# A change to a kernel

A Trainium2 kernel in Tile for eight cores. Each change is traced through the code before it is run; then its result is given, and at the end why.

## The inputs

From the reference program:

~~~python
kernel_name = 'mk_recurrent_d2_jaxref_r8_7eacc9'
~~~

The reference program's inputs, by name, type and shape, before any split over the cores:

~~~text
L0_attn_x: bfloat16 [4, 512, 128]
L0_attn_Wq: bfloat16 [128, 128]
L0_attn_Wk: bfloat16 [128, 128]
L0_attn_Wv: bfloat16 [128, 128]
L0_attn_Wo: bfloat16 [128, 128]
L0_attn_bo: bfloat16 [128]
L0_attn_wk_comp: bfloat16 [16]
L0_attn_wv_comp: bfloat16 [16]
L0_attn_pe: bfloat16 [16, 128]
L0_attn_Wg: bfloat16 [128, 3]
L0_attn_bg: bfloat16 [3]
L0_ffn_W1: bfloat16 [8, 128, 512]
L0_ffn_b1: bfloat16 [8, 512]
L0_ffn_W2: bfloat16 [8, 512, 128]
L0_ffn_b2: bfloat16 [8, 128]
L0_ffn_Wr: bfloat16 [128, 8]
L0_ffn_br: bfloat16 [8]
L1_attn_ln_w: bfloat16 [128]
L1_attn_ln_b: bfloat16 [128]
L1_attn_W_qkv: bfloat16 [128, 384]
L1_attn_b_qkv: bfloat16 [384]
L1_attn_W_proj: bfloat16 [128, 128]
L1_attn_b_proj: bfloat16 [128]
L1_ffn_gate_w: bfloat16 [128, 8]
L1_ffn_gate_b: bfloat16 [8]
L1_ffn_w1: bfloat16 [8, 128, 512]
L1_ffn_b1: bfloat16 [8, 512]
L1_ffn_w2: bfloat16 [8, 512, 128]
L1_ffn_b2: bfloat16 [8, 128]
~~~

## The kernel

This version passes the check below. Parts that the changes do not touch are left out, as marked.

~~~python
import contextlib
import functools
import ml_dtypes
import numpy as np
import concourse.bass as bass
import concourse.tile as tile
from concourse import mybir
from concourse.libnrt import (
    PhysicalAddress,
    get_dma_mask_from_physical,
    logical_to_physical_core_id,
)
F32 = mybir.dt.float32
BF = mybir.dt.bfloat16
U32 = mybir.dt.uint32
AF = mybir.ActivationFunctionType
ALU = mybir.AluOpType
AX = mybir.AxisListType
BIG = 1.0e30
SCALE = float(1.0 / np.sqrt(8.0))
EPS = 1e-5
GROUPS = [list(range(8))]
ACT_SET = 6
def input_shard_spec():
    return {"L0_attn_x": (("core_a", "core_b"), None, None)}
def _bf(a):
    return np.ascontiguousarray(a.astype(ml_dtypes.bfloat16))
@functools.cache
def _tables():
    inv = 1.0 / 10000.0 ** (np.arange(4, dtype=np.float32) * 2.0 / 8)
# ... lines 31 to 33 left out
    for half in range(2):
        pos = np.concatenate([(1 - half) * 256 + np.arange(256), half * 256 + np.arange(256)])
        ang = pos[:, None].astype(np.float32) * inv[None, :]
        C, S = np.cos(ang), np.sin(ang)
        cs.append(np.concatenate([C.T[f_of_d], S.T[f_of_d]], axis=1))
        r = np.arange(32)[:, None]
        mk = np.zeros((32, 8, 96), np.float32)
        kk = np.arange(64)[None, :]
        n = np.arange(32)[None, :]
        for j in range(8):
            ok = (kk <= r + 32) & (kk > r)
# ... lines 45 to 49 left out
        mask.append(np.tile(mk.reshape(32, 768), (4, 1)))
        stab.append(half * 256 + 32 * np.arange(8)[None, :] + (d % 32)[:, None])
    ang = np.arange(512)[:, None].astype(np.float32) * inv[None, :]
    trig = np.concatenate([np.cos(ang), np.sin(ang)], axis=1).reshape(4, 128, 8).transpose(1, 0, 2)
    ident = np.eye(128, dtype=np.float32)
# ... lines 55 to 58 left out
    A = np.zeros((128, 4, 112), np.float32)
    for i in range(4):
        for j in range(4):
            A[32 * i + 3 * j + 0, j, 0:64] = 1
            A[32 * i + 3 * j + 1, j, 64:96] = 1
            A[32 * i + 3 * j + 2, j, 96:112] = 1
    c4 = np.arange(4)[None, :]
    hm = (((d % 32) // 8)[:, None] == c4).astype(np.float32)
    em = ((d % 32)[:, None] == (8 * c4 + 8) % 32).astype(np.float32)
    fm = (f_of_d[:, None] == c4).astype(np.float32)
    ind = ((d // 16)[:, None] == np.arange(8)[None, :]).astype(np.float32)
    ind16 = (d[:, None] == (d % 16)[None, :]).astype(np.float32)
    com_a = np.concatenate([ident, ind16, hm, fm, ind, trig.reshape(128, 32)], axis=1)
    com_b = np.concatenate([rep, A.reshape(128, 448)], axis=1)
    cneg = np.tile((-1e-30 * (np.arange(8) + 1))[None, :], (128, 1))
    iota8 = np.tile(np.arange(8)[None, :], (128, 1))
    kk16 = np.tile((np.arange(16) % 8)[None, :], (128, 1))
    com_f32 = np.concatenate([cneg, iota8, kk16, hm, em, ident[:, 0:8]], axis=1)
    half_f32 = np.stack([np.concatenate([com_f32, t], axis=1) for t in stab]).astype(np.float32)
    return _bf(np.stack(cs)), _bf(np.stack(mask)), half_f32, _bf(com_a), _bf(com_b)
def _ranks(arm):
    base = arm.logical - arm.logical % 8
    phys = [logical_to_physical_core_id(base + q, arm.node_id_4, trn_type="TRN2") for q in range(8)]
    return arm.logical % 8, phys
def _target(arm, rank):
    me, phys = _ranks(arm)
    pa = PhysicalAddress.from_phys(phys[rank], node_id=arm.node_id_4)
    return dict(
        pid=pa.pnc,
        routing_id=pa.rid,
        dma_engine_mask=get_dma_mask_from_physical(int(arm) % 128, phys[rank]),
    )
def kernel(tc, ins, outs):
    nc = tc.nc
    out = outs[0]
    v, sc, g, te = nc.vector, nc.scalar, nc.gpsimd, nc.tensor
    cs_np, mask_np, half_f32_np, com_a_np, com_b_np = _tables()
    t_cs = nc.inline_tensor(cs_np, name="t_cs")
    t_mask = nc.inline_tensor(mask_np, name="t_mask")
    t_half_f32 = nc.inline_tensor(half_f32_np, name="t_half_f32")
    t_com_a = nc.inline_tensor(com_a_np, name="t_com_a")
    t_com_b = nc.inline_tensor(com_b_np, name="t_com_b")
    pid = nc.partition_id()
    half = pid % 2
    sb_cm = tc.sbuf_pool(name="sb", bufs=1)
    with sb_cm as sb:
        cnt = [0]
        pools = {}
        def T(shape, dt=BF, name=None):
            cnt[0] += 1
            return sb.tile(list(shape), dt, name=f"{name or 't'}_{cnt[0]}")
        def psum(tag):
            def alloc(shape, dt=F32):
                cnt[0] += 1
                return pools[tag].tile(list(shape), dt, name=f"{tag}_{cnt[0]}", tag=tag)
            return alloc
        PS, PF, ACC = psum("ps"), psum("pf"), psum("acc")
        EP, RP, OX, FB = psum("ep"), psum("rp"), psum("ox"), psum("ff")
        def mm(o, l, r, start, stop, chk=False):
            return te.matmul(o, l, r, start=start, stop=stop, skip_group_check=not chk)
        x_in = ins["L0_attn_x"]
        xr = T([128, 4, 128], BF, "x")
        nc.sync.dma_start(out=xr[:], in_=x_in[0, :, :].rearrange("(t p) d -> p t d", p=128))
        com = T([128, 304], BF, "com")
        sc.dma_start(out=com[:], in_=t_com_a[:, :])
        sc.add_instruction(
            mybir.InstLoadActFuncSet(
                name=nc.get_next_instruction_name(), act_func_set_id=ACT_SET, ins=[], outs=[]
            )
        )
        ident = com[:, 0:128]
        ind16 = com[:, 128:256]
        hm = com[:, 256:260]
        fm = com[:, 260:264]
        ind = com[:, 264:272]
        trig = com[:, 272:304].rearrange("p (t f) -> p t f", t=4)
        W3 = T([128, 384], BF, "W3")
        nc.sync.dma_start(out=W3[:, 128:256], in_=ins["L0_attn_Wk"][:, :])
        nc.sync.dma_start(out=W3[:, 0:128], in_=ins["L0_attn_Wq"][:, :])
        cst = T([128, 1024], BF, "cst")
        nc.sync.dma_start(out=cst[:], in_=t_cs[bass.ds(half, 1), :, :].squeeze(0))
        Ct, St = cst[:, 0:512], cst[:, 512:1024]
        hf = T([128, 56], F32, "hf")
        nc.sync.dma_start(out=hf[:], in_=t_half_f32[bass.ds(half, 1), :, :].squeeze(0))
        cneg, iota8, kk16 = hf[:, 0:8], hf[:, 8:16], hf[:, 16:32]
        hm32, em32, id8, spos = hf[:, 32:36], hf[:, 36:40], hf[:, 40:48], hf[:, 48:56]
        sc.dma_start(out=W3[:, 256:384], in_=ins["L0_attn_Wv"][:, :])
        W1s, W2s = [], []
        for L in range(2):
            W1s.append(T([128, 8, 512], BF, f"w1_{L}"))
            W2s.append(T([128, 8, 4, 128], BF, f"w2_{L}"))
        def load_w(L, n1, n2):
            for hh in range(2):
                es = slice(4 * hh, 4 * hh + 4)
                nc.sync.dma_start(out=W1s[L][:, es, :], in_=ins[n1][es, :, :].rearrange("e p h -> p e h"))
            for hh in range(2):
                es = slice(4 * hh, 4 * hh + 4)
                nc.sync.dma_start(
                    out=W2s[L][:, es, :, :], in_=ins[n2][es, :, :].rearrange("e (p c) d -> p e c d", c=4)
                )
        wkv = T([128, 2], BF, "wkv")
        v.memset(wkv[:], 0.0)
        pe = T([128, 128], BF, "pe")
        v.memset(pe[:], 0.0)
        rowb = T([128, 400], BF, "rowb")
        v.memset(rowb[:], 0.0)
        b1t = T([128, 8, 4], BF, "b1t")
        b1p = T([128, 512], BF, "b1p")
        v.memset(b1p[:], 0.0)
        g.dma_start(out=wkv[0:16, 0:1], in_=ins["L0_attn_wk_comp"][:].unsqueeze(1))
        g.dma_start(out=wkv[0:16, 1:2], in_=ins["L0_attn_wv_comp"][:].unsqueeze(1))
        Wgr = T([128, 11], BF, "Wgr")
        g.dma_start(out=Wgr[:, 0:3], in_=ins["L0_attn_Wg"][:, :])
        g.dma_start(out=Wgr[:, 3:11], in_=ins["L0_ffn_Wr"][:, :])
        g.dma_start(out=rowb[0:1, 0:3], in_=ins["L0_attn_bg"][:].unsqueeze(0))
        g.dma_start(out=rowb[0:1, 3:11], in_=ins["L0_ffn_br"][:].unsqueeze(0))
        g.dma_start(out=pe[0:16, :], in_=ins["L0_attn_pe"][:, :])
        g.dma_start(out=b1p[0:8, :], in_=ins["L0_ffn_b1"][:, :])
        comb = T([128, 576], BF, "comb")
        nc.sync.dma_start(out=comb[:], in_=t_com_b[:, :])
        rep = comb[:, 0:128]
        Aseg = comb[:, 128:576].rearrange("p (j k) -> p j k", j=4)
        msk2 = T([128, 8, 112], BF, "msk2")
        nc.sync.dma_start(
            out=msk2[:, :, 0:96],
            in_=t_mask[bass.ds(half, 1), :, :].squeeze(0).rearrange("p (j k) -> p j k", j=8),
        )
        load_w(0, "L0_ffn_W1", "L0_ffn_W2")
        nc.sync.dma_start(out=b1t[:], in_=ins["L0_ffn_b1"].rearrange("e (p c) -> p e c", c=4))
        b2pad = T([128, 128], BF, "b2pad")
        g.memset(b2pad[:], 0.0)
        g.dma_start(out=b2pad[0:8, :], in_=ins["L0_ffn_b2"][:, :])
        g.dma_start(out=rowb[0:1, 16:144], in_=ins["L0_attn_bo"][:].unsqueeze(0))
        Wo = T([128, 128], BF, "Wo")
        nc.sync.dma_start(out=Wo[:], in_=ins["L0_attn_Wo"][:, :])
        xo = T([128, 2, 128], BF, "xo")
        nc.sync.dma_start(
            out=xo[:],
            in_=x_in[0, bass.ds(half * 256, 256), :].rearrange("(t p) d -> p t d", p=128),
        )
        Wqkv = T([128, 384], BF, "Wqkv")
        nc.sync.dma_start(out=Wqkv[:], in_=ins["L1_attn_W_qkv"][:, :])
        load_w(1, "L1_ffn_w1", "L1_ffn_w2")
        Wp = T([128, 128], BF, "Wp")
        nc.sync.dma_start(out=Wp[:], in_=ins["L1_attn_W_proj"][:, :])
        lnwb = T([128, 2], BF, "lnwb")
        bqk = T([128, 2], BF, "bqk")
        bv = T([1, 128], BF, "bv")
        gw = T([128, 8], BF, "gw")
        gb = T([128, 8], BF, "gb")
        b1o = T([128, 512], BF, "b1o")
        b2o = T([128, 128], BF, "b2o")
        onerow = ident[:, 0:1].to_broadcast([128, 128])
        rwp = T([128, 2, 128], BF, "rwp")
        v.memset(rwp[:], 0.0)
        xcs = T([128, 128], BF, "xcs")
        v.memset(xcs[:], 0.0)
        wvp = T([128, 128], BF, "wvp")
        v.memset(wvp[:], 0.0)
        Vw = T([64, 8, 16, 9], BF, "Vw")
        v.memset(Vw[:, :, :, 8:9], 1.0)
        Vcs = T([128, 16, 18], BF, "Vcs")
        v.memset(Vcs[:], 0.0)
        v.memset(Vcs[64:96, :, 8:9], 1.0)
        v.memset(Vcs[96:128, :, 17:18], 1.0)
        negm0 = [T([128, 4, 32], BF, "negm0") for _ in range(2)]
        for t in range(2):
            v.memset(negm0[t][:], 0.0)
        V1 = T([128, 4, 16, 9], BF, "V1")
        negm1 = T([128, 2, 4, 4, 32], BF, "negm1")
        wpad = T([128, 2, 128], BF, "wpad")
        every = [T([128, 7, 128], BF, "every") for _ in range(2)]
        for t in range(2):
            v.memset(every[t][:], 0.0)
        zoth = T([128, 256], BF, "zoth")
        cc_cm = tc.collective(
            replica_groups=GROUPS, shared_outs=[zoth[:], every[0][:], every[1][:]], sems=3
        )
        cc = cc_cm.__enter__()
        def rsqrt(var, rows, scale=1.0, bias=EPS, sgn=-0.5, name="rs"):
            l = T([128, rows], F32, name + "l")
            bt = T([128, 1], F32, name + "b")
            v.memset(bt[:], bias)
            sc.activation(l[:], var, AF.Ln, scale=scale, bias=bt[:])
            r = T([128, rows], F32, name)
            sc.activation(r[:], l[:], AF.Exp, scale=sgn)
            return r, l
        W3s = T([128, 256], BF, "W3s")
        w3p = W3[:, 0:256].rearrange("p (a two) -> p a two", two=2)
        w3sp = W3s[:].rearrange("p (a two) -> p a two", two=2)
        w1a, w2a = W1s[0], W2s[0]
        w1v = w1a[:].rearrange("p e (q c) -> p e q c", c=4)
        Wl = T([128, 384], BF, "Wl")
        bcol = T([128, 2], F32, "bcol")
        bqm = T([128, 4], F32, "bqm")
        x1 = T([128, 2, 128], F32, "x1")
        xnT = T([128, 512], BF, "xnT")
        def l0():
            mv = T([128, 4, 2], F32, "mv")
            xn = T([128, 4, 128], BF, "xn")
            for t in range(4):
                st6 = T([128, 6], F32, "st6")
                v.bn_stats(st6[:], xr[:, t, :])
                v.bn_aggr(mv[:, t, :], st6[:])
            rstd, _ = rsqrt(mv[:, :, 1], 4, name="rstd0")
            v.tensor_scalar(w3sp[:, :, 0], w3p[:, :, 1], -1.0, None, ALU.mult)
            v.tensor_copy(w3sp[:, :, 1], w3p[:, :, 0])
            wcx = PS([128, 2])
            mm(wcx[:], ind16, wkv[:], True, True)
            wblk = T([128, 2, 8], F32, "wblk")
            v.tensor_tensor(
                wblk[:],
                ind.unsqueeze(1).to_broadcast([128, 2, 8]),
                wcx[:].unsqueeze(2).to_broadcast([128, 2, 8]),
                ALU.mult,
            )
            for t in range(4):
                v.tensor_scalar(
                    xn[:, t, :], xr[:, t, :], mv[:, t, 0:1], rstd[:, t : t + 1], ALU.subtract, ALU.mult
                )
            RT = T([128, 4, 72], BF, "RT")
            v.tensor_tensor(
                RT[:, :, 0:64].rearrange("p t (f b) -> p t f b", f=8),
# ... lines 282 to 297 left out
            G = T([128, 8, 4, 8], BF, "G")
# ... lines 299 to 337 left out
            kcs = T([128, 48], BF, "kcs")
            v.tensor_scalar(kcs[:, 0:32], ckf[:], pecs[:], None, ALU.add)
            qsb = T([128, 1], BF, "qsb")
            v.tensor_copy(qsb[:], qsum[:])
# ... lines 342 to 347 left out
            im8 = T([128, 8], F32, "im8")
            v.max(im8[:], imps[:])
            ix8 = T([128, 8], U32, "ix8")
            v.max_index(ix8[:], im8[:], imps[:])
# ... lines 352 to 354 left out
            qT = T([128, 256], BF, "qT")
            v.tensor_tensor(qT[:], q12[:, 0, :], q12[:, 1, :], ALU.add)
            qk_s = T([128, 2, 512], BF, "k12")
            pos = T([128, 2, 8], F32, "pos")
            v.scalar_tensor_tensor(
# ... lines 360 to 363 left out
                ALU.mult,
                ALU.add,
            )
            v.tensor_tensor(qk_s[:, 0, :], kps[:, 0, :], Ct, ALU.mult)
            v.tensor_tensor(qk_s[:, 1, :], kps[:, 1, :], St, ALU.mult)
            kT = T([128, 512], BF, "kT")
            v.tensor_tensor(kT[:], qk_s[:, 0, :], qk_s[:, 1, :], ALU.add)
            kall = T([128, 8, 112], BF, "kall")
            hT = T([128, 8, 4, 256], BF, "hT0")
# ... lines 373 to 378 left out
            for i in range(2):
                idx = g.value_load(ix8[0:1, i : i + 1], min_val=0, max_val=31)
                cols.append((idx * 16 + (1 - half) * 256) % 512)
            g.tensor_scalar(qbd[:, :, 3, :], qv, hm32[:, 3:4], None, ALU.mult)
            for i in range(2):
                g.tensor_copy(
# ... lines 385 to 403 left out
            g.memset(wpad[:], 0.0)
            def ups(*chunks, on="A", pool=None):
                for ch in chunks:
                    e, c2 = divmod(ch, 2)
# ... lines 408 to 421 left out
                    for k in range(2):
# ... lines 423 to 425 left out
                        else:
                            v.tensor_scalar(ho[:, k, :], hp[:, k, :], bias, 0.0, ALU.add, ALU.max)
            sc.activation(kall[:, :, 64:96], kcs[:, 0:32].unsqueeze(1).to_broadcast([128, 8, 32]), AF.Copy)
            ups(0, 1)
            for c in range(1, 3):
                sc.activation(qbd[:, :, c, :], qv, AF.Copy, scale=hm32[:, c : c + 1])
            v.tensor_tensor(
                msk2[:, :, 96:112],
# ... lines 434 to 438 left out
            v.tensor_copy(kall[:, :, 32:64], kT[:, 256:512].rearrange("p (j k) -> p j k", j=8))
            v.tensor_scalar(qbd[:, :, 0, :], qv, hm32[:, 0:1], None, ALU.mult)
            def down(t, eh, pool):
                yp = pool([128, 4, 128])
# ... lines 443 to 459 left out
            def vproj0(hh):
                vp = ACC([64, 4, 128])
                for k in range(4):
                    j = 4 * hh + k
                    mm(vp[:, k, :], xnT[:, 224 + 32 * j : 288 + 32 * j], W3[:, 256:384], True, True)
                sc.activation(
                    Vw[:, 4 * hh : 4 * hh + 4, :, 0:8],
                    vp[:].rearrange("p j (h d) -> p j h d", h=16),
                    AF.Copy,
                )
# ... lines 470 to 486 left out
            def rmax(t, i):
                v.tensor_reduce(
                    R4[t][:, i, :, :],
                    rps[t][i][:].rearrange("p j (s k) -> p j s k", k=16),
                    AX.X,
                    ALU.max,
                )
            def mneg(t):
                R = R4[t]
                M3 = T([128, 4, 4, 3], F32, "M3")
                v.tensor_reduce(M3[:, :, :, 0:1], R[:, :, :, 0:4], AX.X, ALU.max)
                v.tensor_reduce(M3[:, :, :, 1:2], R[:, :, :, 4:6], AX.X, ALU.max)
                v.tensor_copy(M3[:, :, :, 2:3], R[:, :, :, 6:7])
                v.tensor_scalar(
# ... lines 501 to 503 left out
                    -1.0,
                    ALU.max,
                    ALU.mult,
                )
            def ntr(t):
                nTp = ACC([128, 128], BF)
                te.transpose(nTp[:], negm0[t][:].rearrange("p i r -> p (i r)"), ident)
                return nTp
            def ncopy(nTp):
                nT = T([128, 128], BF, "nT")
                v.tensor_copy(nT[:], nTp[:])
                return nT
# ... lines 516 to 532 left out
            def l0_exp(t, tps):
                PT = T([112, 4, 4, 4, 32], BF, "PT")
                for i in range(4):
                    sc.activation(
                        PT[:, i, :, :, :].rearrange("p c j q -> p j c q"),
                        tps[i][:].rearrange("p j (c q) -> p j c q", c=4),
                        AF.Exp,
                        scale=SCALE,
                    )
                return PT
# ... lines 543 to 572 left out
            def l0_norm(t, ow, ocs):
                den = T([128, 3, 16], F32, "den")
                ocv = ocs[:].rearrange("p h (s k) -> p s h k", s=2)
                v.tensor_scalar(den[:, 0:2, :], ocv[:, :, :, 8], 1e-30, None, ALU.max)
                v.tensor_scalar(den[:, 2, :], ow[:, :, 8], 1e-30, None, ALU.max)
                v.reciprocal(den[:], den[:])
                v.tensor_tensor(
# ... lines 580 to 592 left out
            def l0_add(o3):
                o01 = T([128, 128], BF, "o01")
                fl = o3[:].rearrange("p s h d -> p s (h d)")
                v.tensor_tensor(o01[:], fl[:, 0], fl[:, 1], ALU.add)
                v.tensor_tensor(o01[:], o01[:], fl[:, 2], ALU.add)
                return o01
            def l0_proj(t, o01):
                oTp = PS([128, 128], BF)
                te.transpose(oTp[:], o01[:], ident)
                v.tensor_copy(oT[:, 128 * t : 128 * t + 128], oTp[:])
                s0 = PS([128, 128])
                mm(s0[:], onerow, rowb[:, 16:144], True, False)
                mm(s0[:], oT[:, 128 * t : 128 * t + 128], Wo[:], False, True)
                return s0
            ups(2, pool=ACC)
            sr = T([128, 2, 8], F32, "sr")
            v.tensor_tensor(sr[:], lgs[:, :, 3:11], cneg.unsqueeze(1).to_broadcast([128, 2, 8]), ALU.max)
            glg = T([128, 2, 3], F32, "glg")
            v.tensor_copy(glg[:], lgs[:, :, 0:3])
            m8 = T([128, 2, 8], F32, "m8")
            for t in range(2):
                v.max(m8[:, t, :], sr[:, t, :])
            gmx = T([128, 2], F32, "gmx")
            v.reduce_max(gmx[:], glg[:], axis=AX.X)
# ... lines 617 to 624 left out
            rex = T([128, 2, 8], F32, "rex")
            sc.activation(rex[:], rd[:], AF.Exp)
            gex = T([128, 2, 3], F32, "gex")
            sc.activation(gex[:], glg[:], AF.Exp)
            vcp = ACC([128, 128])
            mm(vcp[:], xcs[:], W3[:, 256:384], True, False)
# ... lines 631 to 634 left out
            vproj0(1)
            ups(3, 4, 5)
            mneg(0)
            v.tensor_tensor(rex[:], rex[:], rmask[:], ALU.mult)
# ... lines 639 to 644 left out
            for i in range(1, 4):
                rmax(1, i)
            ups(6, 7, 8, 9, 10)
            mneg(1)
            rsum = T([128, 2], F32, "rsum")
# ... lines 650 to 657 left out
            down(0, 0, ACC)
            ups(11)
            tps0 = l0_sc(0, nT0)
            nTp1 = ntr(1)
# ... lines 662 to 667 left out
            v.tensor_copy(rwT[:], rwTp[:])
            ups(14, 15, on="D")
            ups(12, 13)
            tps1 = l0_sc(1, nT1)
            PT1 = l0_exp(1, tps1)
# ... lines 673 to 683 left out
            g.tensor_copy(lnw32[:], lnwb[:, 0:1])
            g.tensor_scalar(Wl[:], Wqkv[:], lnw32[:], None, ALU.mult)
            y0 = ACC([128, 2, 128])
            for t in range(2):
                mm(y0[:, t, :], rwT[:, 128 * t : 128 * t + 128], b2pad[:], t == 0, False)
            for e4 in range(2):
                for t in range(2):
                    for e in range(4 * e4, 4 * e4 + 4):
                        mm(y0[:, t, :], ident, ys0[:, t, e, :], False, e == 7)
            e1 = T([128, 2, 128], F32, "g0e")
            yc = T([128, 2, 128], F32, "g0y")
            v.tensor_scalar(yc[:], y0[:], -40.0, None, ALU.max)
            sc.activation(e1[:], yc[:], AF.Exp, scale=-1.0)
            sc.activation(e1[:], e1[:], AF.Ln, bias=1.0)
            sc.activation(e1[:], e1[:], AF.Exp, scale=-1.0)
            s0_1 = l0_proj(1, o01_1)
            bcp = PF([128, 2])
# ... lines 701 to 703 left out
            mm(bvp[:], lnwb[:, 1:2], Wqkv[:, 256:384], True, True)
            v.tensor_tensor(bcol[:], bcp[:], bqk[:], ALU.add)
            v.tensor_scalar(bqm[:], hm32, bcol[:, 0:1], None, ALU.mult)
            v.tensor_tensor(rowb[0:1, 272:400], bvp[:], bv[:], ALU.add)
            g0 = T([128, 2, 128], F32, "g0g")
            v.tensor_tensor(g0[:], e1[:], y0[:], ALU.mult)
            for t, s0 in ((0, s0_0), (1, s0_1)):
                tmp = T([128, 128], F32, "tmp")
                v.tensor_tensor(tmp[:], g0[:, t, :], s0[:], ALU.mult)
                v.tensor_tensor(x1[:, t, :], tmp[:], xo[:, t, :], ALU.add)
        def l1():
            mv1 = T([128, 2, 2], F32, "mv1")
            for t in range(2):
                st6 = T([128, 6], F32, "st6b")
                v.bn_stats(st6[:], x1[:, t, :])
                v.bn_aggr(mv1[:, t, :], st6[:])
            rs, lrs = rsqrt(mv1[:, :, 1], 2, scale=1.0 + EPS, bias=EPS * EPS, name="rs1")
            rstd1, _ = rsqrt(mv1[:, :, 1], 2, name="rstd1")
            irs = T([128, 2], F32, "irs")
            sc.activation(irs[:], lrs[:], AF.Exp, scale=0.5)
            ir2 = T([128, 2], F32, "ir2")
            v.tensor_tensor(ir2[:], irs[:], rstd1[:], ALU.mult)
            zn = T([128, 2, 128], BF, "zn")
            z = T([128, 2, 128], F32, "z")
            for t in range(2):
                v.tensor_scalar(zn[:, t, :], x1[:, t, :], mv1[:, t, 0:1], rs[:, t : t + 1], ALU.subtract, ALU.mult)
            zTp = RP([128, 256], BF)
            for t in range(2):
# ... lines 732 to 734 left out
            for t in range(2):
                g.tensor_scalar(z[:, t, :], x1[:, t, :], mv1[:, t, 0:1], rstd1[:, t : t + 1], ALU.subtract, ALU.mult)
            for arm in tc.SwitchCoreId([mybir.EngineType.Pool], n=256):
                me, _ = _ranks(arm)
                cc.remote_dma(zoth[:], zT[:], remote_sem=cc.sems[0], **_target(arm, me ^ 1))
                cc.wait_inc(cc.sems[0], 16, acquire=[zoth[:]])
            lp = RP([128, 2, 8])
            for t in range(2):
                mm(lp[:, t, :], zT[:, 128 * t : 128 * t + 128], gw[:], True, True)
            qp1 = FB([128, 256])
            mm(qp1[:], Wl[:, 0:128], zT[:], True, True)
            qb1 = T([128, 4, 256], BF, "qb1")
            def qmask(c):
                sc.activation(
                    qb1[:, c, :], qp1[:], AF.Identity, bias=bqm[:, c : c + 1], scale=hm32[:, c : c + 1]
                )
            k1 = T([128, 512], BF, "k1")
            k1x = T([128, 4, 512], BF, "k1x")
            def kproj(src, o):
                kp_ = (RP if o else EP)([128, 256])
                mm(kp_[:], Wl[:, 128:256], src, True, True)
                sc.activation(k1[:, 256 * o : 256 * o + 256], kp_[:], AF.Identity, bias=bcol[:, 1:2])
                ks = slice(256 * o, 256 * o + 256)
                for c in range(4):
                    g.tensor_scalar(
                        k1x[:, c, ks], k1[:, ks], hm32[:, c : c + 1], em32[:, c : c + 1], ALU.mult, ALU.add
                    )
            def vproj(src, o):
                vp_ = EP([128, 2, 128])
                for t in range(2):
                    mm(vp_[:, t, :], src[:, 128 * t : 128 * t + 128], Wl[:, 256:384], True, False)
                    mm(vp_[:, t, :], onerow, rowb[:, 272:400], False, True)
                return vp_
            def vproj_ev(vp_, o):
                sc.activation(
                    V1[:, 2 * o : 2 * o + 2, :, 0:8], vp_[:].rearrange("p t (h d) -> p t h d", h=16), AF.Copy
                )
            lg = T([128, 2, 8], F32, "lg")
            for t in range(2):
                v.scalar_tensor_tensor(lg[:, t, :], lp[:, t, :], ir2[:, t : t + 1], gb[:], ALU.mult, ALU.add)
            n8 = T([128, 2, 8], F32, "n8")
            i8 = T([128, 2, 8], U32, "i8")
            for t in range(2):
                v.max(n8[:, t, :], lg[:, t, :])
                v.max_index(i8[:, t, :], n8[:, t, :], lg[:, t, :])
            ld = T([128, 2, 8], F32, "ld")
            v.tensor_tensor(ld[:], lg[:], n8[:, :, 0:1].to_broadcast([128, 2, 8]), ALU.subtract)
            qmask(0)
            kproj(zT[:], 0)
            lex = T([128, 2, 8], F32, "lex")
            sc.activation(lex[:], ld[:], AF.Exp)
            d2 = T([128, 2], F32, "d2")
            v.tensor_tensor(d2[:], n8[:, :, 1], n8[:, :, 0], ALU.subtract)
            p2 = T([128, 2], F32, "p2")
            sc.activation(p2[:], d2[:], AF.Exp)
            lsum = T([128, 2], F32, "lsum")
            v.reduce_sum(lsum[:], lex[:], axis=AX.X)
            v.reciprocal(lsum[:], lsum[:])
            i2f = T([128, 2, 2], F32, "i2f")
            v.tensor_copy(i2f[:], i8[:, :, 0:2])
            dif = T([128, 2], F32, "dif")
            v.scalar_tensor_tensor(dif[:], p2[:], 0.0, i2f[:, :, 1], ALU.is_gt, ALU.mult)
            v.tensor_tensor(dif[:], dif[:], i2f[:, :, 0], ALU.max)
            v.tensor_tensor(lsum[:], lsum[:], ir2[:], ALU.mult)
            oh = wpad[:, :, 32:40]
            v.tensor_tensor(
                oh,
                iota8.unsqueeze(1).to_broadcast([128, 2, 8]),
                dif[:].unsqueeze(2).to_broadcast([128, 2, 8]),
                ALU.is_equal,
            )
            v.tensor_tensor(lex[:], lex[:], lsum[:].unsqueeze(2).to_broadcast([128, 2, 8]), ALU.mult)
            v.tensor_tensor(wpad[:, :, 0:8], lex[:], oh, ALU.mult)
            vproj_ev(vproj(zT[:], 0), 0)
            ox = OX([128, 512])
            for _ in range(4):
                mm(ox[:], ident, xnT[:], True, True)
            qmask(1)
            qmask(2)
            kproj(zoth[:], 1)
            vp1 = vproj(zoth[:], 1)
            wTp = RP([128, 256], BF)
            for t in range(2):
                te.transpose(wTp[:, 128 * t : 128 * t + 128], wpad[:, t, :], ident)
            wT = T([128, 256], BF, "wT")
            sc.activation(wT[:], wTp[:], AF.Copy)
            vproj_ev(vp1, 1)
            qmask(3)
            trq = ox[:, 288:416]
            os_ = [ox[:, 144 * t : 144 * t + 144].rearrange("p (h k) -> p h k", h=16) for t in range(2)]
            res = [T([128, 128], BF, "res") for _ in range(2)]
            w1, w2 = W1s[1], W2s[1]
            w1v1 = w1[:].rearrange("p e (q c) -> p e q c", c=4)
            b1ov = b1o[:].rearrange("p (q c) -> p q c", c=4)
            hT1 = T([128, 4, 256], BF, "hT1")
            ys = T([128, 2, 8, 128], BF, "ys")
            us = [(t, c) for t in range(2) for c in range(4)]
            rps, qxs, PTs1, hps, ysr = {}, {}, {}, {}, {}
            def R(u, i):
                t, c = us[u]
                P = slice(32 * i, 32 * i + 32)
                rps[u, i] = RP([128, 512])[:]
                mm(rps[u, i], qb1[P, c, 128 * t : 128 * t + 128], k1[P, :], True, True)
            def r(u, i):
                t, c = us[u]
                row = (8 * c + 8) % 32
                with nc.allow_low_precision(reason="softmax shift"):
                    v.tensor_reduce(negm1[:, t, c, i, row : row + 1], rps[u, i], AX.X, ALU.max, negate=True)
            def TR(u):
                t, c = us[u]
                mm(trq, negm1[:, t, c].rearrange("p i r -> p (i r)"), ident, True, True)
            def QX(u):
                t, c = us[u]
                qx = T([128, 128], BF, "qx")
                v.tensor_tensor(qx[:], trq, qb1[:, c, 128 * t : 128 * t + 128], ALU.add)
                qxs[u] = qx
            def E(u, k):
                t, c = us[u]
                if k == 0:
                    PTs1[u] = T([128, 4, 4, 128], BF, "PT1")
                PT, qx = PTs1[u], qxs[u]
                for i in (2 * k, 2 * k + 1):
                    tp = EP([128, 512])
                    P = slice(32 * i, 32 * i + 32)
                    for kt in range(4):
                        ks = slice(128 * kt, 128 * kt + 128)
                        mm(tp[:, ks], k1x[P, c, ks], qx[P, :], kt == 0, kt == 3)
                    sc.activation(
                        PT[:, i, :, :], tp[:].rearrange("p (a q) -> p a q", a=4), AF.Exp, scale=SCALE
                    )
            def V(u, i0=0, i1=4):
                t, c = us[u]
                for i in range(i0, i1):
                    h = 4 * i + c
                    for kt in range(4):
                        mm(os_[t][:, h, :], PTs1[u][:, i, kt, :], V1[:, kt, h, :], kt == 0, kt == 3)
            def up(n):
                c2, k, part = n // 4, (n // 2) % 2, n % 2
                c = 2 * c2 + k
                if n % 4 == 0:
                    hps[0] = FB([128, 2, 256])
                hp = hps[0]
                for e in range(4 * part, 4 * part + 4):
                    mm(hp[:, k, :], w1v1[:, e, :, c], xe1[:, e, :], e == 0 and k == 0, False)
                if part:
                    mm(hp[:, k, :], b1ov[:, :, c], wT[:], False, True)
                if n % 4 == 3:
                    sc.activation(hT1[:, 2 * c2 : 2 * c2 + 2, :], hp[:], AF.Relu)
            def down(n):
                t, e, part = (n // 2) % 2, 4 * (n // 4), n % 2
                if part == 0:
                    ysr[0] = FB([128, 4, 128])
                yp = ysr[0]
                for c in range(2 * part, 2 * part + 2):
                    mm(yp[:], hT1[:, c, 128 * t : 128 * t + 128], w2[:, e : e + 4, c, :], c == 0, c == 3)
                if part:
                    yr = T([128, 4, 128], BF, "ysr")
                    sc.activation(yr[:], yp[:], AF.Copy)
                    g.tensor_tensor(
                        ys[:, t, e : e + 4, :],
                        yr[:],
                        oh[:, t, e : e + 4].unsqueeze(2).to_broadcast([128, 4, 128]),
                        ALU.mult,
                    )
            def ysum(y1, part):
                if part == 0:
                    for t in range(2):
                        mm(y1[:, t, :], wT[:, 128 * t : 128 * t + 128], b2o[:], t == 0, False)
                for t in range(2):
                    for e in range(4 * part, 4 * part + 4):
                        mm(y1[:, t, :], ident, ys[:, t, e, :], False, e == 7)
            def out_norm(t):
                o = os_[t]
                rc = T([128, 16], F32, "rc")
                v.reciprocal(rc[:], o[:, :, 8])
                on = T([128, 128], BF, "on")
                v.tensor_tensor(
                    on[:].rearrange("p (h d) -> p h d", h=16),
                    o[:, :, 0:8],
                    rc[:].unsqueeze(2).to_broadcast([128, 16, 8]),
                    ALU.mult,
                )
                return on
            def out_proj(t, on):
                sp = RP([128, 128])
                mm(sp[:], onerow, rowb[:, 144:272], True, False)
                oTp = RP([128, 128], BF)
                te.transpose(oTp[:], on[:], ident)
                oT1 = T([128, 128], BF, "oT1")
                v.tensor_copy(oT1[:], oTp[:])
                mm(sp[:], oT1[:], Wp[:], False, True)
                return sp
            def send(t):
                for arm in tc.SwitchCoreId([mybir.EngineType.Pool], n=256):
                    me, phys = _ranks(arm)
                    if me != 0:
                        cc.remote_dma(
                            every[t][:, me - 1, :], res[t][:], remote_sem=cc.sems[1 + t], **_target(arm, 0)
                        )
                    else:
                        n_in = sum(
                            get_dma_mask_from_physical(phys[q], phys[0]).bit_count() for q in range(1, 8)
                        )
                        cc.wait_inc(cc.sems[1 + t], n_in, acquire=[every[t][:]])
            xe1 = T([128, 8, 256], BF, "xe1")
            wb = T([128, 8, 256], BF, "wb")
            def bcast(e0, n, bp_):
                for k in range(n):
                    e = e0 + k
                    mm(bp_[:, k, :], ident[:, e : e + 1].to_broadcast([128, 128]), wT[:], True, True)
                sc.activation(wb[:, e0 : e0 + n, :], bp_, AF.Copy)
            def xmul(e, n, eng):
                eng.tensor_tensor(
                    xe1[:, e : e + n, :],
                    wb[:, e : e + n, :],
                    zT[:].unsqueeze(1).to_broadcast([128, n, 256]),
                    ALU.mult,
                )
            R(0, 0)
            R(0, 1)
            R(0, 2)
            r(0, 0)
            r(0, 1)
            bcast(0, 2, EP([128, 2, 256])[:])
            bcast(2, 2, EP([128, 2, 256])[:])
            R(0, 3)
            r(0, 2)
            r(0, 3)
            bcast(4, 2, EP([128, 2, 256])[:])
            bcast(6, 2, FB([128, 2, 256])[:])
            R(1, 0)
            mm(ox[:], ident, xnT[:], True, True)
            xmul(0, 2, v)
            xmul(2, 2, g)
            e1 = T([128, 2, 128], F32, "g1e")
            yc = T([128, 2, 128], F32, "g1y")
            g1 = T([128, 2, 128], F32, "g1g")
            zb = T([128, 128], F32, "g1z")
            ups = [functools.partial(up, n) for n in range(8)]
            dns = [functools.partial(down, n) for n in range(8)]
            F = {2: ups[3:6], 3: ups[6:8], 4: dns[0:2], 5: dns[2:5], 6: dns[5:8]}
            TR(0)
            R(1, 1)
            QX(0)
            xmul(4, 2, v)
            xmul(6, 2, g)
            R(1, 2)
            E(0, 0)
            ups[0]()
            r(1, 0)
            r(1, 1)
            R(1, 3)
            E(0, 1)
            ups[1]()
            r(1, 2)
            R(2, 0)
            R(2, 1)
            r(1, 3)
            ups[2]()
            for u in range(2, 8):
                fs = list(F.get(u, ()))
                if u == 7:
                    y1 = FB([128, 2, 128])
                    fs = [functools.partial(ysum, y1, k) for k in range(2)]
                TR(u - 1)
                r(u, 0)
                QX(u - 1)
                fs[0]()
                R(u, 2)
                R(u, 3)
                E(u - 1, 0)
                r(u, 1)
                r(u, 2)
                V(u - 2)
                fs[1]()
                if u < 7:
                    R(u + 1, 0)
                    R(u + 1, 1)
                r(u, 3)
                E(u - 1, 1)
                if len(fs) > 2:
                    fs[2]()
            TR(7)
            v.tensor_scalar(yc[:], y1[:], -40.0, None, ALU.max)
            sc.activation(e1[:], yc[:], AF.Exp, scale=-1.0)
            QX(7)
            on0 = out_norm(0)
            E(7, 0)
            V(6)
            E(7, 1)
            sp0 = out_proj(0, on0)
            w0 = T([128, 128], F32, "w0")
            v.tensor_tensor(w0[:], z[:, 0, :], sp0[:], ALU.add)
            sc.activation(e1[:], e1[:], AF.Ln, bias=1.0)
            sc.activation(e1[:], e1[:], AF.Exp, scale=-1.0)
            V(7)
            on1 = out_norm(1)
            v.tensor_tensor(g1[:], e1[:], y1[:], ALU.mult)
            g.tensor_tensor(w0[:], w0[:], g1[:, 0, :], ALU.mult)
            g.tensor_tensor(res[0][:], w0[:], x1[:, 0, :], ALU.add)
            send(0)
            sp1 = out_proj(1, on1)
            v.tensor_tensor(zb[:], g1[:, 1, :], z[:, 1, :], ALU.mult)
            v.tensor_tensor(zb[:], zb[:], x1[:, 1, :], ALU.add)
            s1 = T([128, 128], F32, "s1")
            v.tensor_tensor(s1[:], sp1[:], g1[:, 1, :], ALU.mult)
            v.tensor_tensor(res[1][:], s1[:], zb[:], ALU.add)
            send(1)
            return res
        E3 = {mybir.EngineType.PE, mybir.EngineType.Activation, mybir.EngineType.DVE}
        def scoped(spec, body, engines):
            with contextlib.ExitStack() as st:
                for tag, bufs in spec:
                    pools[tag] = st.enter_context(tc.psum_pool(name=tag, bufs=bufs))
                with tc.manual_schedule(engines=engines):
                    return body()
        scoped((("ps", 4), ("pf", 2), ("acc", 2)), l0, E3 | {mybir.EngineType.Pool})
        res = scoped((("ep", 3), ("rp", 3), ("ox", 1), ("ff", 1)), l1, E3)
        cc_cm.__exit__(None, None, None)
        of = out[:, :, :].rearrange("b s d -> (b s) d")
        rest = of[256:2048, :].rearrange("(r t p) d -> p r t d", p=128, t=2)
        for t in range(2):
            sc.dma_start(out=of[128 * t : 128 * t + 128, :], in_=res[t][:])
            nc.sync.dma_start(out=rest[:, :, t, :], in_=every[t][:])
~~~

## The check

Each version is built for the chip and then run in the instruction-level simulator with its race detector on. The run must end, and the outputs must be finite and agree with the reference within bounds. A version can fail by a data race, a semaphore race, a deadlock, NaN or inf, wrong values, a read of memory that it has not written, or a refusal by the build. The simulator fills memory that was never written with NaN and refuses most reads of bytes that still belong to an earlier tile. Tile gives a tile its slot at its first write; tiles of one tag take their slots in the order in which the code first writes them, while other ready work may be reordered; a deadlock over slots is found when the kernel is built.

## Change 1, to the kernel above

~~~diff
--- before.py
+++ after.py
@@ -227,12 +227,10 @@
         V1 = T([128, 4, 16, 9], BF, "V1")
         negm1 = T([128, 2, 4, 4, 32], BF, "negm1")
         wpad = T([128, 2, 128], BF, "wpad")
-        every = [T([128, 7, 128], BF, "every") for _ in range(2)]
-        for t in range(2):
-            v.memset(every[t][:], 0.0)
+        every = nc.dram_tensor("gathered", [1792, 128], BF)
         zoth = T([128, 256], BF, "zoth")
         cc_cm = tc.collective(
-            replica_groups=GROUPS, shared_outs=[zoth[:], every[0][:], every[1][:]], sems=3
+            replica_groups=GROUPS, shared_outs=[zoth[:], every[:, :]], sems=2
         )
         cc = cc_cm.__enter__()
         def rsqrt(var, rows, scale=1.0, bias=EPS, sgn=-0.5, name="rs"):
@@ -822,7 +820,7 @@
             qmask(3)
             trq = ox[:, 288:416]
             os_ = [ox[:, 144 * t : 144 * t + 144].rearrange("p (h k) -> p h k", h=16) for t in range(2)]
-            res = [T([128, 128], BF, "res") for _ in range(2)]
+            res = T([128, 2, 128], BF, "res")
             w1, w2 = W1s[1], W2s[1]
             w1v1 = w1[:].rearrange("p e (q c) -> p e q c", c=4)
             b1ov = b1o[:].rearrange("p (q c) -> p q c", c=4)
@@ -924,18 +922,17 @@
                 v.tensor_copy(oT1[:], oTp[:])
                 mm(sp[:], oT1[:], Wp[:], False, True)
                 return sp
-            def send(t):
+            def send():
                 for arm in tc.SwitchCoreId([mybir.EngineType.Pool], n=256):
                     me, phys = _ranks(arm)
                     if me != 0:
-                        cc.remote_dma(
-                            every[t][:, me - 1, :], res[t][:], remote_sem=cc.sems[1 + t], **_target(arm, 0)
-                        )
+                        dst = every[256 * (me - 1) : 256 * me, :].rearrange("(t p) d -> p t d", p=128)
+                        cc.remote_dma(dst, res[:], remote_sem=cc.sems[1], **_target(arm, 0))
                     else:
                         n_in = sum(
                             get_dma_mask_from_physical(phys[q], phys[0]).bit_count() for q in range(1, 8)
                         )
-                        cc.wait_inc(cc.sems[1 + t], n_in, acquire=[every[t][:]])
+                        cc.wait_inc(cc.sems[1], n_in, acquire=[every[:, :]])
             xe1 = T([128, 8, 256], BF, "xe1")
             wb = T([128, 8, 256], BF, "wb")
             def bcast(e0, n, bp_):
@@ -969,10 +966,9 @@
             e1 = T([128, 2, 128], F32, "g1e")
             yc = T([128, 2, 128], F32, "g1y")
             g1 = T([128, 2, 128], F32, "g1g")
-            zb = T([128, 128], F32, "g1z")
             ups = [functools.partial(up, n) for n in range(8)]
             dns = [functools.partial(down, n) for n in range(8)]
-            F = {2: ups[3:6], 3: ups[6:8], 4: dns[0:2], 5: dns[2:5], 6: dns[5:8]}
+            F = {2: ups[3:6], 3: ups[6:8], 4: dns[0:2], 5: dns[2:4], 6: dns[4:6], 7: dns[6:8]}
             TR(0)
             R(1, 1)
             QX(0)
@@ -985,17 +981,14 @@
             r(1, 1)
             R(1, 3)
             E(0, 1)
+            R(2, 0)
             ups[1]()
             r(1, 2)
-            R(2, 0)
             R(2, 1)
             r(1, 3)
             ups[2]()
             for u in range(2, 8):
                 fs = list(F.get(u, ()))
-                if u == 7:
-                    y1 = FB([128, 2, 128])
-                    fs = [functools.partial(ysum, y1, k) for k in range(2)]
                 TR(u - 1)
                 r(u, 0)
                 QX(u - 1)
@@ -1015,31 +1008,32 @@
                 if len(fs) > 2:
                     fs[2]()
             TR(7)
-            v.tensor_scalar(yc[:], y1[:], -40.0, None, ALU.max)
-            sc.activation(e1[:], yc[:], AF.Exp, scale=-1.0)
             QX(7)
             on0 = out_norm(0)
+            y1 = FB([128, 2, 128])
+            ysum(y1, 0)
             E(7, 0)
             V(6)
             E(7, 1)
             sp0 = out_proj(0, on0)
             w0 = T([128, 128], F32, "w0")
             v.tensor_tensor(w0[:], z[:, 0, :], sp0[:], ALU.add)
+            ysum(y1, 1)
+            v.tensor_scalar(yc[:], y1[:], -40.0, None, ALU.max)
+            sc.activation(e1[:], yc[:], AF.Exp, scale=-1.0)
             sc.activation(e1[:], e1[:], AF.Ln, bias=1.0)
             sc.activation(e1[:], e1[:], AF.Exp, scale=-1.0)
             V(7)
             on1 = out_norm(1)
+            sp1 = out_proj(1, on1)
             v.tensor_tensor(g1[:], e1[:], y1[:], ALU.mult)
             g.tensor_tensor(w0[:], w0[:], g1[:, 0, :], ALU.mult)
-            g.tensor_tensor(res[0][:], w0[:], x1[:, 0, :], ALU.add)
-            send(0)
-            sp1 = out_proj(1, on1)
-            v.tensor_tensor(zb[:], g1[:, 1, :], z[:, 1, :], ALU.mult)
-            v.tensor_tensor(zb[:], zb[:], x1[:, 1, :], ALU.add)
+            g.tensor_tensor(res[:, 0, :], w0[:], x1[:, 0, :], ALU.add)
             s1 = T([128, 128], F32, "s1")
-            v.tensor_tensor(s1[:], sp1[:], g1[:, 1, :], ALU.mult)
-            v.tensor_tensor(res[1][:], s1[:], zb[:], ALU.add)
-            send(1)
+            v.tensor_tensor(s1[:], z[:, 1, :], sp1[:], ALU.add)
+            v.tensor_tensor(s1[:], s1[:], g1[:, 1, :], ALU.mult)
+            v.tensor_tensor(res[:, 1, :], s1[:], x1[:, 1, :], ALU.add)
+            send()
             return res
         E3 = {mybir.EngineType.PE, mybir.EngineType.Activation, mybir.EngineType.DVE}
         def scoped(spec, body, engines):
@@ -1052,7 +1046,5 @@
         res = scoped((("ep", 3), ("rp", 3), ("ox", 1), ("ff", 1)), l1, E3)
         cc_cm.__exit__(None, None, None)
         of = out[:, :, :].rearrange("b s d -> (b s) d")
-        rest = of[256:2048, :].rearrange("(r t p) d -> p r t d", p=128, t=2)
-        for t in range(2):
-            sc.dma_start(out=of[128 * t : 128 * t + 128, :], in_=res[t][:])
-            nc.sync.dma_start(out=rest[:, :, t, :], in_=every[t][:])
+        nc.sync.dma_start(out=of[256:2048, :], in_=every[:, :])
+        sc.dma_start(out=of[0:256, :].rearrange("(t p) d -> p t d", p=128), in_=res[:])
~~~

### Trace

1. The diff in order.
 - Buffers: the two SBUF `every` tiles `[128,7,128]` and their memsets go. `every = nc.dram_tensor("gathered", [1792, 128], BF)` replaces them, and `sems` goes from 3 to 2.
 - `res`: two `[128,128]` tiles become one `[128,2,128]`.
 - `send`: one remote DMA per core on `cc.sems[1]`, into rows `256*(me-1)` to `256*me`.
 - `zb` goes; `F` moves downs 4 to 7 later and adds `7: dns[6:8]`.
 - `R(2, 0)` (tag `rp`) moves ahead of `ups[1]()`.
 - `y1` (tag `ff`) is first written after the loop, and `yc` and its Exp move with it.
 - `out_proj(1)` precedes `g1`; the tail computes `s1` in another form and sends once.
 - Output: one DRAM-to-DRAM copy of `every`, one store of `res`.

2. Semaphores. The exchange keeps `cc.sems[0]` with `cc.wait_inc(cc.sems[0], 16, acquire=[zoth[:]])`. The gather uses index 1, the last legal index of `sems=2`. Each of ranks 1 to 7 issues one DMA with the mask `_target` gives towards rank 0. Core 0 waits for the sum of the bit counts of those seven masks. Formerly each semaphore took one DMA per sender and the same `n_in`; now one semaphore takes one DMA per sender, so the count is unchanged. Could a partial sum pass the wait? `n_in` is the full total, so every sender's increments are needed. No second gather shares the semaphore.

3. Row geometry. For `me=1` the rows are 0 to 255, for `me=4` 768 to 1023, for `me=7` 1536 to 1791, so all 1792 rows are covered without overlap. `rearrange("(t p) d -> p t d", p=128)` gives `[128,2,128]`, matching `res[:]`. Partition steps on the SBUF side lie in dim 0. `of[256:2048, :]` has 1792 rows, in rank order, as the old `(r t p)` view had. The `res` store maps t to rows 128t to 128t+127 and fills 0 to 255.

4. Ordering of the gather and its reader. On core 0 the Pool's `wait_inc` carries `acquire=[every[:, :]]`, and the sync copy reads the same name after `cc_cm.__exit__`. The acquire is the recorded access that the later read depends on. The Trainium skill's DMA page says the full semaphore count means the data landed, DRAM targets included. No early reader exists.

5. Who writes `every` on cores 1 to 7? The removed lines were `v.memset(every[t][:], 0.0)`. Now only remote writes fill the tensor, and they all target rank 0. Ranks 1 to 7 still execute `nc.sync.dma_start(out=of[256:2048, :], in_=every[:, :])`, so they copy bytes that their own core never received. On core 0 all 1792 rows are covered, by step 3. Do the other copies reach a compared value? In the passing code those rows on ranks 1 to 7 were zeros, finite but not the result. A comparison of them against the reference would already have failed. So the compared rows 256 to 2047 are core 0's. What stays exposed is whether unwritten internal DRAM is refused or its NaN is tested on the other cores. The printed lines do not settle that; it is a real risk. Nothing computes with these bytes: the only consumer is a copy to `out`.

6. `rp` slots at the moved `R(2, 0)`, three buffers. Before it, `R(1,0)`, `R(1,1)` and `R(1,2)` hold the slots. `r(1,0)` and `r(1,1)` release two. `R(1,3)` takes one and `R(2,0)` the other. `R(2,1)` then needs `r(1,2)`, which precedes it in the code. `r(1,0)` and `r(1,1)` wait only on PE work already queued, so PE cannot wait on itself. For u=2: `r(2,0)` frees the slot for `R(2,3)`, and `r(2,1)`, `r(2,2)` free the slots for `R(3,0)`, `R(3,1)`. At u=7 no further `R` follows, and `r(7,3)` clears the last.

7. `ff`, one buffer. `ups[3]` closes hidden chunks 0 and 1. `ups[4]` to `ups[7]` allocate once, at n=4, and close at n=7 in u=3. The downs run in pairs: u=4 has 0 and 1, u=5 has 2 and 3, u=6 has 4 and 5, u=7 has 6 and 7. Each pair allocates at part 0, and its `sc.activation(yr[:], yp[:], AF.Copy)` at part 1 releases the bank. `y1` takes its slot at `ysum(y1, 0)`, after down 7 and its ACT copy in the code. That copy waits only on earlier PE work. No cycle forms. The loop reads `fs[0]` and `fs[1]`; all trips have both, and u=2 has a third.

8. `ys` coverage. Downs 0 and 2 write experts 0 to 3 for t=0 and 1; downs 4 and 6 write 4 to 7 (closed by parts 1, 3, 5 and 7). `ysum(y1, 0)` reads 0 to 3, `ysum(y1, 1)` reads 4 to 7. All are issued by u=7, and the Pool writes are tracked through `ys`. The Pool multiply is outside the manual engines but has no dependence on the tail.

9. `y1` accumulation. `mm(..., t == 0, False)` starts the bank once; t=1's first write finds cleared bits and overwrites. `[128,2,128]` fp32 is 1024 bytes, one bank. Between the two halves PE writes `ep`, `ox` and `rp` banks only, so nothing clears the bits. `yc` follows `ysum(y1, 1)`, and both DVE reads of `y1` come after the `e == 7` matmuls.

10. Tail order on each engine. DVE: `QX(7)`, norm 0, the copy in `out_proj(0)`, `w0`, `yc`, norm 1, the copy in `out_proj(1)`, `g1`, `s1`, `res`. PE: `TR(7)`, ysum 0, E and V work, `out_proj(0)`, ysum 1, `V(7)`, `out_proj(1)`. `w0` releases `sp0` before `oTp` of `out_proj(1)` needs an `rp` slot; it stands earlier on DVE. `V(7)` needs PT from ACT, which is ahead of the e1 chain. `on0` reads t=0 columns only, complete since `V(3)`.

 Does `on0` collide with `V(6)` in the `ox` bank? Both use the one tile `ox`, and Tile's bank tracking orders the two engines.

11. Arithmetic and operands. Old: `sp1*g1 + (g1*z + x1)`. New: `(z + sp1)*g1 + x1`, equal apart from rounding. `s1` is written before its in-place use. At most one operand is a PSUM input in each DVE instruction. The Pool touches `w0`, `g1`, `x1`, `res`, all SBUF. `send()` reads both halves of `res`, one written by Pool and one by DVE, ahead of it through tracked writes. SBUF use falls.

12. Forecast. Slots, semaphore count, row map and the tail arithmetic close. The riskiest access is the copy of `every` on ranks 1 to 7, unwritten there since the memset left. It would surface as an unwritten read or NaN if the simulator or the check looks at those cores' DRAM copies. On core 0 `cc.wait_inc(cc.sems[1], n_in, acquire=[every[:, :]])` closes it. As the compared rows come only from core 0, a pass is somewhat more likely than not.

Verdict before the run: it passes the check (chance of passing: 60 in 100).

### Result

The version produced NaN or inf.

~~~text
concourse.bass_interp.WorkerFailure: Worker process crashed during simulation: 2 (exit code 1), 3 (exit code 1), 4 (exit code 1), 5 (exit code 1), 6 (exit code 1), 7 (exit code 1), 8 (exit code 1)
Worker 2 raised bass_rust.NonfiniteError: gathered has 229376 nan elements, 100%
(The other workers' errors are in this exception's `raised`, and on stderr.)
~~~

## Trying a fix

Step 5 found this: `gathered` is the DRAM tensor behind `every`; 229376 elements are its 1792 x 128, 100% unwritten on the seven named workers, which fit ranks 1 to 7. The repair restores the removed zero fill, placed before `cc_cm.__enter__()` so gathered rows land after it.

~~~diff
--- before.py
+++ after.py
@@ -229,4 +229,7 @@
         wpad = T([128, 2, 128], BF, "wpad")
         every = nc.dram_tensor("gathered", [1792, 128], BF)
+        ezero = T([128, 14, 128], BF, "ezero")
+        v.memset(ezero[:], 0.0)
+        nc.sync.dma_start(out=every[:, :].rearrange("(a p) d -> p a d", p=128), in_=ezero[:])
         zoth = T([128, 256], BF, "zoth")
         cc_cm = tc.collective(
~~~

The 14 blocks of 128 rows cover all 1792, so every rank copies finite bytes. `ezero` takes 3584 bytes per partition, what the two old tiles took. The new risk is order: the fill is now a DMA to a plain DRAM tensor, and the remote writes must follow it. Listing `every[:, :]` in `shared_outs` should order them as it ordered the memsets. A later value fault may still be hidden, but a pass is likely. Chance of passing: 82 in 100.

The patched version passed the check.

The run confirms that a local fill of `every` ends the failure and raises no race; the patched version was not run on a chip. For the cause's "100% unwritten on the seven named workers", the printed error gives that figure for worker 2 alone. The patch quiets the check: rank 0's result is the same, and ranks 1 to 7 again copy zeros as filler. It gives up 3584 of the bytes per partition that the change had freed.

## Why change 1 failed

The rule comes from the check: the simulator fills never-written memory with NaN, and a NaN or a read of such memory can fail a version. It holds on every core, also where the bytes are only copied. Before the change `v.memset(every[t][:], 0.0)` protected the final copy on the cores that receive nothing.

On a chip only the checker objects: ranks 1 to 7 would copy stale bytes into output rows that held only zeros in the passing kernel too, and rank 0's result would be unaffected (not run).

The trace in hindsight. Step 5 found the place and then stopped, with "The printed lines do not settle that" and "Nothing computes with these bytes: the only consumer is a copy to `out`." It left open whether a NaN on a core whose rows are not compared would be noticed. The check as given settles it, because a plain copy is a read of unwritten memory. Step 12 named this access as the riskiest, weighed a certain event on seven cores as a mere possibility, and forecast a pass.

Steps 2 and 3, on the semaphore count and the row map, hold, and the patched version passed with both unchanged.

To carry over. When a gather buffer loses its initial fill, check every core that reads it, not only the one that receives: on a core that gets no sends, even a plain copy to an unused output is a read of unwritten memory.
